# A change to a kernel

A Trainium2 kernel in Tile. Each change is traced through the code before it is run; then its result is given, and at the end why.

## The inputs

The reference program's inputs, by name, type and shape:

~~~text
x: float32 [64, 32, 512]
itok_B_0_15: int32 [64]
itok_B_6_15: int32 [64]
itok_Bx16_0_63: int32 [64, 16]
itok_B_207_1644: int32 [64]
L0_cond_weights: float32 [16, 32, 32]
L1_cond_base_weight: float32 [512, 512]
L1_cond_base_bias: float32 [512]
L1_cond_lora_A_w: float32 [32, 16, 512]
L1_cond_lora_B_w: float32 [32, 512, 16]
L2_cond_Wq: float32 [4096, 512]
L2_cond_Wk: float32 [1024, 512]
L2_cond_Wv: float32 [1024, 512]
L2_cond_Wo: float32 [512, 4096]
L2_cond_q_norm_w: float32 [128]
L2_cond_k_norm_w: float32 [128]
L2_cond_k_cache: float32 [64, 32, 8, 128]
L2_cond_v_cache: float32 [64, 32, 8, 128]
L3_cond_weights: float32 [16, 32, 32]
~~~

## The kernel

This version passes the check below. Parts that the changes do not touch are left out, as marked.

~~~python
import math
from contextlib import ExitStack
import numpy as np
import concourse.bass as bass
import concourse.tile as tile
from concourse import mybir
from concourse._compat import with_exitstack
from concourse.masks import make_identity
F32 = mybir.dt.float32
I32 = mybir.dt.int32
AF = mybir.ActivationFunctionType
ALU = mybir.AluOpType
AX = mybir.AxisListType
PSUM = bass.MemoryType.PSUM
DRAM = bass.MemoryType.DRAM
# ... lines 16 to 23 left out
P = 128
B, S, HID = 64, 32, 512
NT = B * S // P
NB = P // S
NC = HID // P
D = 128
HK, REP = 8, 4
NPAIR = HK // 2
NG = 2
KG = HK // NG
L = 512
LA = L + S
PAGES, PSIZE = 64, 32
NPP = L // PSIZE
# ... lines 38 to 43 left out
CUT = 9 * PSIZE
# ... lines 45 to 71 left out
):
# ... lines 73 to 82 left out
    const = ctx.enter_context(tc.tile_pool(name="const", bufs=1))
    dram = ctx.enter_context(tc.tile_pool(name="dram", bufs=1, space=DRAM))
    wpool = ctx.enter_context(tc.tile_pool(name="weights", bufs=1))
    small = ctx.enter_context(tc.tile_pool(name="small", bufs=4))
# ... lines 87 to 89 left out
    ident = const.tile([P, P], F32, name="ident")
    make_identity(nc, ident)
    def same_batch(pool):
        same = pool.tile([P, P], F32, name="same")
        nc.gpsimd.memset(same, 0.0)
        for j in range(NB):
            nc.gpsimd.memset(same[j * S : (j + 1) * S, j * S : (j + 1) * S], 1.0)
        return same
    lane = const.tile([P, 1], I32, name="lane")
    nc.gpsimd.iota(lane, pattern=[[0, 1]], base=0, channel_multiplier=1)
# ... lines 100 to 105 left out
    lane32_f, lane16_f = lanes("lane32", S), lanes("lane16", RANK)
    def rows_of(pool, name, source, n, size, lanes, times=1.0, first=0.0, tag=None):
        i = pool.tile([P, n], I32, name=name, tag=tag or name)
        for c in range(0, n, 64):
# ... lines 110 to 114 left out
            nc.vector.tensor_scalar(i[:, c : c + m], f[:, :m], times, first, ALU.mult, ALU.add)
        return i
    cond_rows = rows_of(
        const, "cond_rows", ints_sb[:, I_COND : I_COND + NT], NT, S, lane32_f
# ... lines 119 to 123 left out
    def channel_diagonal(pool, same, table, t):
        rows = pool.tile([P, S], F32, name="mix_rows", bufs=2)
        gather(rows, table, cond_rows[:, t : t + 1])
        diag = pool.tile([P, NB, S], F32, name="mix_diag", bufs=4)
        nc.vector.tensor_tensor(
            diag,
            rows.unsqueeze(1).to_broadcast([P, NB, S]),
            same.rearrange("p (j c) -> p j c", j=NB),
            ALU.mult,
        )
        return diag
    w_sb = {}
    def load_kv_weights(g, kind, i, queue=nc.sync):
        if i == 0:
            w_sb[kind] = wpool.tile(
                [P, NC, KG * D], F32, name=f"w{'kv'[kind]}{g}", tag=f"w{kind}"
            )
        queue.dma_start(
# ... lines 142 to 144 left out
    def load_q_weights(g, k, i, queue=nc.sync):
        if i == 0:
            w_sb["q", k] = wpool.tile([P, NC, REP * D], F32, name=f"wq{g}_{k}", tag=f"w{2 + k}")
        part = slice(i * NC // 2, (i + 1) * NC // 2)
        queue.dma_start(out=w_sb["q", k][:, part], in_=wq[KG * g + k][:, part])
    def load_o_weights(k, i, queue=nc.sync):
        if i == 0:
            tag = f"w{(1, 0, 2, 3, 4, 5, 6, 7)[k]}"
            w_sb["o", k] = wpool.tile([P, REP, HID], F32, name=f"wo{k}", tag=tag)
        part = slice(i * REP // 2, (i + 1) * REP // 2)
        queue.dma_start(out=w_sb["o", k][:, part], in_=wo[k][:, part])
    x_dram = [dram.tile([P, HID], F32, name=f"x_{t}") for t in range(NT)]
    xT_dram = [dram.tile([P, NC, P], F32, name=f"xT_{t}") for t in range(NT)]
    xS_dram = [dram.tile([P, 2, NC, P], F32, name=f"xS_{p}") for p in range(NT // 2)]
    rot_dram = [dram.tile([P, 2, 2, D], F32, name=f"rot_{t}") for t in range(NT)]
    kT_dram = [dram.tile([PAGES, D, KG * PSIZE], F32, name=f"kT_{g}") for g in range(NG)]
    v_dram = [dram.tile([PAGES * PSIZE, KG * D], F32, name=f"v_{g}") for g in range(NG)]
    vn_dram = [
# ... lines 163 to 169 stand in the diff
        [dram.tile([P, KG * REP, P], F32, name=f"o_{g}_{t}") for t in range(NT)] for g in range(NG)
    ]
    with ExitStack() as l2:
        proj = ExitStack()
        proj_pool = proj.enter_context(tc.tile_pool(name="proj", bufs=1, side="right"))
        first = ExitStack()
        first_pool = first.enter_context(tc.tile_pool(name="first", bufs=1, side="right"))
        start = ExitStack()
        start_pool = start.enter_context(tc.tile_pool(name="start", bufs=1, side="right"))
        ps_s = l2.enter_context(tc.tile_pool(name="ps_s", bufs=1, space=PSUM))
        ps_t = l2.enter_context(tc.tile_pool(name="ps_t", bufs=1, space=PSUM))
        ps_m = l2.enter_context(tc.tile_pool(name="ps_m", bufs=1, space=PSUM))
        ps_a = first.enter_context(tc.tile_pool(name="ps_a", bufs=1, space=PSUM))
        room = {}
        LAG = 2
        VLAG = LAG + 1
        SLOTS = NB * KG
        steps = [(g, t) for g in range(NG) for t in range(NT)]
        units = [(s, j) for s in range(len(steps)) for j in range(NB)]
        lo, hi = slice(0, NC // 2), slice(NC // 2, NC)
        class Turn:
            def __init__(self, g, c, pool, bufs):
                self.g, self.c, self.pool, self.bufs = g, c, pool, bufs
                self.first = 2 * g * PAGES * PSIZE + c * P
                self.rows = pool.tile([P, 2, 2 * D], F32, name="page_rows", bufs=bufs)
                nc.sync.dma_start(out=self.rows, in_=self.cached(0))
            def cached(self, what):
                return bass.AP(
                    tensor=kv_cache.tensor,
                    offset=kv_cache.offset + self.first * 4 * D + what * 2 * D,
                    ap=[[4 * D, P], [PAGES * PSIZE * 4 * D, 2], [1, 2 * D]],
                )
            def turn(self):
                if self.g:
                    self.ps = ps_t.tile([P, HID], F32, name="pageT_ps", tag="t")
                else:
                    self.ps = ps_s.tile([P, 2 * HID], F32, name="s_ps")
                for k in range(KG):
                    nc.tensor.transpose(
                        self.ps[:, k * P : (k + 1) * P],
                        self.rows[:, k // 2, (k % 2) * D : (k % 2 + 1) * D],
                        ident,
                    )
            def keep(self):
                self.turned = self.rows.rearrange("d i f -> d (i f)").rearrange(
                    "d (p k s) -> d p k s", p=4, k=KG
                )
                nc.scalar.copy(
                    self.turned, self.ps[:, :HID].rearrange("d (k p s) -> d p k s", k=KG, p=4)
                )
            def store(self):
# ... lines 221 to 225 left out
                nc.sync.dma_start(
                    out=kT_dram[self.g][4 * c : 4 * c + 4].rearrange("p d f -> d p f"),
                    in_=self.turned.rearrange("d p k s -> d p (k s)"),
                )
        norm_w = {}
        def angles():
# ... lines 232 to 240 left out
            pos = start_pool.tile([P, NT], F32, name="pos")
            nc.vector.tensor_scalar(
                pos, ints_sb[:, I_POS : I_POS + NT], 1.0, lane32_f, ALU.mult, ALU.add
            )
            n = NT * D // 2
            trig = w_sb["trig"] = wpool.tile([P, 2, NT, D // 2], F32, name="trig", tag="w8")
            first_two = wpool.tile([P, 2, NT, D // 2], F32, name="angles", tag="w6")
# ... lines 248 to 252 left out
            nc.vector.tensor_tensor(
                angle,
                pos.unsqueeze(2).to_broadcast([P, NT, D // 2]),
                freq.unsqueeze(1).to_broadcast([P, NT, D // 2]),
# ... lines 257 to 284 left out
            for name, scale in (("q", -SCALE * ROOT), ("k", ROOT)):
                raw = raw_of[name]
                for what in ("cos", "sin"):
                    norm_w[name, what] = start_pool.tile(
                        [P, 2, D // 2], F32, name=f"{name}_{what}"
# ... lines 290 to 294 left out
        def rotary(t):
            if t < 2:
                step = pair_of[0].steps[t]
                step.rot = {kind: rotary_tile(pair_of[0], kind, t) for kind in "qk"}
# ... lines 299 to 301 left out
            for kind in "qk":
                for i, what in enumerate(("cos", "sin")):
                    nc.vector.tensor_tensor(
                        (step.rot if t < 2 else rot_of[t])[kind][:, i, :].rearrange(
# ... lines 306 to 317 left out
        def store_rotary(t):
            rot = pair_of[0].steps[t].rot if t < 2 else rot_of.pop(t)
            for i, kind in enumerate("qk"):
                nc.sync.dma_start(out=rot_dram[t][:, i], in_=rot[kind])
        class First:
            def __init__(self, t):
                self.t = t
            def load(self):
                t = self.t
                self.x = first_pool.tile([P, HID], F32, name="x_sb", bufs=4)
                nc.sync.dma_start(out=self.x, in_=x[t * P : (t + 1) * P, :])
            def fetch(self):
                self.rows = first_pool.tile([P, S], F32, name="mix_rows", bufs=2)
                gather(self.rows, w0, cond_rows[:, self.t : self.t + 1])
                if self.t:
                    self.fetch_b()
            def fetch_b(self):
                if self.t % 2 == 0:
                    at = slice(self.t // 2, self.t // 2 + 1)
                    lora["b"] = first_pool.tile([P, HID], F32, name="b_rows", bufs=2)
                    gather(lora["b"], lora_b, lora["rows"][:, at])
                self.b_rows = lora["b"]
            def fetch_a(self):
# ... lines 341 to 346 stand in the diff
                    self.rows.unsqueeze(1).to_broadcast([P, NB, S]),
# ... lines 348 to 366 stand in the diff
                    nc.tensor.transpose(
                        self.ps_of_turn[:, c, :], src[:, c * P : (c + 1) * P], ident
                    )
            def turn_a(self):
                self.turn(lora["a"], "aT", "to")
                self.ps_of_a = self.ps_of_turn
            def keep_a(self):
# ... lines 374 to 381 stand in the diff
            def ranks(self):
                self.h = ps_a.tile([P, P], F32, name="h_ps", tag="tx")
                for c in range(NC):
                    nc.tensor.matmul(
                        self.h,
                        lhsT=lora["aT"][:, c, :],
                        rhs=self.xT[:, c, :],
                        start=(c == 0),
                        stop=(c == NC - 1),
                    )
            def own_ranks(self):
                self.hT = first_pool.tile([P, P], F32, name="hT", bufs=2)
                nc.vector.tensor_tensor(self.hT, self.h, lora["mask"][self.t % 2], ALU.mult)
            def linear(self, chunks):
                if chunks[0] == 0:
                    self.ps = ps_a.tile([P, HID], F32, name="l1_ps", tag="l")
                for c in chunks:
                    nc.tensor.matmul(
                        self.ps,
                        lhsT=self.xT[:, c, :] if c < NC else self.hT,
                        rhs=lora["base"][:, c, :] if c < NC else self.b_rows,
                        start=(c == 0),
                        stop=(c == NC),
                    )
            def turn_out(self):
                self.turn(self.x, "x2T", "to")
            def keep_out(self):
                p, i = divmod(self.t, 2)
                pool = first_pool if p or i else proj_pool
                name = "ab"[i]
                self.x2T = pool.tile([P, NC, P], F32, name=f"x_{name}")
                nc.scalar.copy(self.x2T, self.ps_of_turn)
                if (p, i) == (0, 0):
                    pair_of[0].x[name] = self.x2T
            def sums(self):
                p = self.t // 2
                pool = first_pool if p else proj_pool
                a, b = first_of[self.t - 1].x2T, self.x2T
                s = pool.tile([P, NC, P], F32, name="x_12")
                nc.vector.tensor_tensor(s[:, lo], b[:, lo], b[:, hi], ALU.add)
                nc.vector.tensor_tensor(s[:, hi], s[:, lo], a[:, lo], ALU.subtract)
                r = pool.tile([P, NC, P], F32, name="x_34")
# ... lines 424 to 426 left out
                if p == 0:
                    pair_of[0].x["12"], pair_of[0].x["34"] = s, r
            def queue(self):
                return nc.sync if self.t < NT - 3 else nc.gpsimd
            def store_x(self):
                self.queue().dma_start(out=x_dram[self.t], in_=self.x)
            def store(self):
                self.queue().dma_start(out=xT_dram[self.t], in_=self.x2T)
            def store_sums(self):
                for i in (0, 1):
# ... lines 437 to 442 stand in the diff
                mask_i, pattern=[[-RANK, NB], [0, S]], base=-i * P // 2, channel_multiplier=1
            )
            low = first_pool.tile([P, P], F32, name="mask_low", tag="mix_diag", bufs=2)
            mask = first_pool.tile([P, P], F32, name=f"lora_mask{i}")
            nc.vector.tensor_scalar(low, mask_i, 0.0, None, ALU.is_ge)
            nc.vector.tensor_scalar(mask, mask_i, float(RANK), None, ALU.is_lt)
            nc.vector.tensor_tensor(mask, mask, low, ALU.mult)
            return mask
        class Step:
            def __init__(self, s):
                self.g, self.t = steps[s]
                self.rot = {}
        class Pair:
            def __init__(self, i):
                self.g, p = divmod(i, NT // 2)
                self.first = p == 0
                self.last = p == NT // 2 - 1
                self.p = p
                self.x = {}
                self.steps = []
                for j in (0, 1):
                    s = step_of[2 * i + j] = Step(2 * i + j)
                    self.steps.append(s)
            def load(self, name):
# ... lines 467 to 472 left out
                n = NC // 2 if name == "b" else NC
                self.x[name] = proj_pool.tile([P, n, P], F32, name=f"x_{name}2" if name == "b" else f"x_{name}")
                nc.sync.dma_start(out=self.x[name], in_=src)
            def load_rotary(self, kind):
                for i, step in enumerate(self.steps):
                    step.rot[kind] = rotary_tile(self, kind, i)
                    nc.sync.dma_start(
                        out=step.rot[kind], in_=rot_dram[step.t][:, "qk".index(kind)]
                    )
        KV = "kv"
        def block_sum(b, what):
# ... lines 484 to 487 left out
            if what != 3 and w_sb[key, what] is None:
                shape = [P, NC // 2, REP * D] if b == KV else [P, 2, NC // 2, REP * D]
# ... lines 490 to 507 left out
        class Block:
# ... lines 509 to 517 left out
            def __init__(self, pair, b, slots):
                self.pair, self.b, self.slots = pair_of[pair], b, slots
            def project(self, i, c):
                x, half, w = self.ORDER[i]
                if c == 0 and i % 2 and self.slots[2 * i] in range(front + 22, -2):
                    self.ps = ps_s.tile([P, 2 * HID], F32, name="s_ps")[:, :HID]
                elif c == 0:
                    self.ps = ps_m.tile([P, HID], F32, name="proj_ps", tag="m")
                nc.tensor.matmul(
                    self.ps,
# ... lines 528 to 538 left out
            def take(self, i):
# ... lines 540 to 543 left out
                elif i == 1:
                    self.early = self.late if self.b == KV else self.new()
# ... lines 546 to 548 left out
                elif i == 3:
                    if self.b == KV:
                        self.early = self.new()
                    self.v = (self.early if self.b == KV else self.late)[:, 1]
# ... lines 553 to 560 left out
            def store_values(self, i):
                step = self.pair.steps[i]
                nc.sync.dma_start(
                    out=vn_dram[step.g][step.t], in_=self.late[:, i].rearrange("p h d -> p (h d)")
                )
        class Norm:
            def __init__(self, block, i):
                self.block, self.i = block, i
                self.ss = small.tile([P, 2, REP], F32, name="ss")
            def squares(self, half):
                block = self.block
                self.raw = block.late if self.i == 1 else block.early
                sq = proj_pool.tile([P, D], F32, name="sq")
                for h in range(REP):
# ... lines 575 to 577 left out
            def power(self):
                nc.gpsimd.tensor_scalar(self.ss, self.ss, D * EPS, None, ALU.add)
                self.rstd = small.tile([P, 2 * REP], F32, name="rstd")
                nc.gpsimd.tensor_tensor(
                    self.rstd,
                    self.ss.rearrange("p i h -> p (i h)"),
                    minus_half.to_broadcast([P, 2 * REP]),
                    ALU.pow,
                )
            def scale(self):
                raw = self.raw.rearrange("p i h d -> p (i h) d")
                nc.vector.tensor_tensor(
                    raw, raw, self.rstd.unsqueeze(2).to_broadcast([P, 2 * REP, D]), ALU.mult
                )
            def turns(self, what, d):
                if self.i == KV:
                    rot = self.block.pair.rot_k[:, :, what, d]
                    return rot.unsqueeze(2).to_broadcast([P, 2, REP, d.stop - d.start])
                rot = self.block.pair.steps[self.i].rot["q"][:, what, d]
                return rot.unsqueeze(1).to_broadcast([P, 2 * REP, d.stop - d.start])
            def heads(self, x):
                return x if self.i == KV else x.rearrange("p i h d -> p (i h) d")
            def straight(self):
                self.a = proj_pool.tile([P, 2, REP, D], F32, name="rot_a", bufs=2)
                nc.vector.tensor_tensor(
                    self.heads(self.a), self.heads(self.raw), self.turns(0, slice(0, D)), ALU.mult
                )
            def swapped(self):
                self.b = proj_pool.tile([P, 2, REP, D], F32, name="rot_b")
                half = D // 2
                for i in (0, 1):
                    dst, src = [slice(j * half, (j + 1) * half) for j in (i, 1 - i)]
                    nc.vector.tensor_tensor(
                        self.heads(self.b)[..., dst],
                        self.heads(self.raw)[..., src],
# ... lines 613 to 618 left out
            def turn(self):
                self.turned = self.raw.rearrange("p i h d -> p (i h d)").rearrange(
                    "p (c m s) -> p c m s", c=NC, s=S
                )
                nc.vector.transpose(
                    self.turned, self.a.rearrange("p i h (c e) -> p c (i h) e", c=NC)
                )
            def store(self):
                pair = self.block.pair
                for i in (0, 1) if self.i == KV else (self.i,):
                    step = pair.steps[i]
                    if self.i == KV:
# ... lines 631 to 645 stand in the diff
                self.s, self.j = units[u]
                g, t = steps[self.s]
                self.g, self.t = g, t
                b = t * NB + self.j
                self.kT = room["kT"].tile([P, NPP + 1 + KG, KG, PSIZE], F32, name="kT")
                at = b * NC
                for i in range(NPP // NC):
                    _, page = nc.values_load_multi_w_load_instructions(
                        table[i * S : i * S + 1, at : at + NC],
                        engines=[SP],
                        min_val=0,
# ... lines 657 to 659 left out
                    for c in range(NC):
                        nc.sync.dma_start(
                            out=self.kT[:, c * (NPP // NC) + i].rearrange("p k s -> p (k s)"),
# ... lines 663 to 665 left out
            def fetch_values(self):
                at = slice(self.b * NC + len(self.v), self.b * NC + len(self.v) + 1)
                v = room["v"].tile([P, KG * D], F32, name="v_sb", bufs=8)
                gather(v, v_dram[self.g][:, :], v_rows[:, at])
                self.v.append(v)
            def mask(self):
                self.pen = room["attn"].tile([P, LA], F32, name="pen")
                nc.gpsimd.tensor_scalar(
                    self.pen, key_f, seq_f[:, self.b : self.b + 1], BIG, ALU.is_ge, ALU.mult
                )
            def fetch_new(self):
                self.v_new = room["v"].tile([P, D], F32, name="v_new", bufs=NB)
                nc.sync.dma_start(
                    out=self.v_new,
                    in_=vn_dram[self.g][self.t][self.j * S : (self.j + 1) * S, :].rearrange(
                        "s (k d) -> k s d", k=KG
# ... lines 682 to 690 stand in the diff
                self.sm, self.total, self.pT = {}, {}, {}
            def scores(self, k):
                q = self.kT[:, NPP + 1 + k].rearrange("p h s -> p (h s)")
                ps = ps_s.tile([P, 2 * HID], F32, name="s_ps")
                last_scores[:] = [ps]
                first, n1 = HID - CUT, CUT // PSIZE
                nc.tensor.matmul(
                    ps[:, first:HID], lhsT=q, rhs=self.kT[:, :n1, k, :], start=True, stop=True
                )
                nc.tensor.matmul(
                    ps[:, HID : first + LA], lhsT=q, rhs=self.kT[:, n1 : NPP + 1, k, :], start=True, stop=True
                )
                sm = self.sm[k] = room["attn"].tile([P, LA], F32, name="sm", bufs=3)
                top = small.tile([P, 1], F32, name="top")
                nc.vector.tensor_tensor_reduce(
                    out=sm,
                    in0=ps[:, first : first + LA],
# ... lines 708 to 715 left out
                nc.scalar.activation(sm, sm, AF.Exp, bias=top, scale=-1.0, accum_out=total)
# ... lines 717 to 722 left out
            def flip_new(self):
                if last_scores:
                    ps = last_scores.pop()[:, :P]
                else:
                    ps = ps_s.tile([P, 2 * HID], F32, name="s_ps")[:, :P]
                nc.tensor.transpose(ps, self.new.rearrange("p k s -> p (k s)"), ident)
                self.pT_new = room["attn"].tile([P, P], F32, name="pT_new", bufs=NB)
                nc.scalar.copy(self.pT_new, ps)
            def flip(self, k):
                ps = ps_t.tile([P, NC, P], F32, name="pT_ps", tag="t")
                for c in range(NC):
                    nc.tensor.transpose(ps[:, c, :], self.sm[k][:, c * P : (c + 1) * P], ident)
                pT = self.pT[k] = room["attn"].tile([P, NC, P], F32, name="pT")
                nc.vector.tensor_copy(pT, ps)
            def values(self, k, chunks):
                if self.j == 0 and chunks[0] == 0:
                    o_of[self.s, k] = room["o"].tile([P, NB, P], F32, name="o_ps", tag=f"o{k}")
# ... lines 740 to 748 left out
            def values_new(self):
                for k in range(KG):
                    rows_k = slice(k * S, (k + 1) * S)
                    nc.tensor.matmul(
                        o_of[self.s, k][:, self.j, :],
                        lhsT=self.v_new[rows_k, :],
                        rhs=self.pT_new[rows_k, :],
                        start=False,
                        stop=(self.j == NB - 1),
                        skip_group_check=True,
                    )
        def finish(s, k, copy):
            o_ps = o_of.pop((s, k))
            if s == len(steps) - 1 and k == KG - 1:
# ... lines 763 to 769 stand in the diff
                o_ps.rearrange("p j (h s) -> p h j s", h=REP),
# ... lines 771 to 778 stand in the diff
        def at(slot, where, do, *args):
            plan.setdefault((slot, where), []).append((do, args))
        def run(slot, where):
            for do, args in plan.pop((slot, where), ()):
                do(*args)
        step_of, pair_of, unit_of, turn_of, first_of = {}, {}, {}, {}, {}
        o_of, oT_of, rot_of = {}, {}, {}
        pieces = []
        busy = {}
        ROOM = 2.0
        COST = {"scale": 1.2, "straight": 1.2, "swapped": 1.3, "turn": 1.2}
        NEXT = {"scale": "straight", "straight": "swapped", "swapped": "turn"}
        def norm_piece(slot):
            for piece in pieces:
                ready, norm, name = piece
                if ready <= slot and busy.get(slot, 0) + COST[name] <= ROOM:
                    break
            else:
                return
            busy[slot] = busy.get(slot, 0) + COST[name]
            getattr(norm, name)()
# ... lines 800 to 806 stand in the diff
                at(slot + 1, "take", norm.sum)
            pieces[at_piece] = (slot + 2 * later, norm, NEXT[name])
        def begin_norm(slot, norm):
            at(slot + 1, "power", norm.power)
            pieces.append((slot + 2, norm, "scale"))
        def begin_block(pair, b, slots):
            block = Block(pair, b, slots)
            norms = [Norm(block, KV)] if b == KV else [Norm(block, 0), Norm(block, 1)]
            for i in range(7):
                for c in (0, 1):
                    at(slots[2 * i + c], "pe", block.project, i, c)
                last = slots[2 * i + 1]
                at(last, "act" if i == 0 else "take" if last < 0 else "dve", block.take, i)
                if b == KV:
                    squares = {4: (0, 0), 5: (0, 1)}.get(i)
                    if i in (1, 6):
                        at(last, "store", block.store_values, i // 5)
                else:
                    squares = {1: (0, 0), 4: (0, 1), 5: (1, 1), 6: (1, 0)}.get(i)
                if squares:
                    norm = norms[squares[0]]
                    at(last, "act", norm.squares, squares[1])
                    if i == (5 if b == KV else (4, 6)[squares[0]]):
                        at(last, "pe", begin_norm, last, norm)
                busy[last] = busy.get(last, 0) + 0.7 * (0, 1, 1, 1, 1, 2, 1)[i]
        def call(table, key, name, *args):
            getattr(table[key], name)(*args)
# ... lines 834 to 846 stand in the diff
                        at(home + w, "store", make, pair_of, i + 1, Pair, i + 1)
                    at(home + w, "store", call, pair_of, i + 1, "load", name)
            if i == 0:
                at(home + 4, "store", call, pair_of, 0, "load", "b")
            if i:
                at(home + 2, "fetch", call, pair_of, i, "load_rotary", "k")
                at(home + 9, "fetch", call, pair_of, i, "load_rotary", "q")
            for b, slots in (
                (KV, (0, 0, 1, 2, 3, 3, 4, 5, 6, 6, 7, 8, 9, 9)),
                (0, (10, 11, 12, 12, 13, 14, 15, 15, 16, 17, 18, 18, 19, 20)),
                (1, (21, 21, 22, 23, 24, 24, 25, 26, 27, 27, 28, 29, 30, 30)),
            ):
                slots = [home + w for w in slots]
                at(slots[0], "fetch", begin_block, i, b, slots)
# ... lines 861 to 876 left out
            if p == NT // 2 - 1:
                if g == NG - 1:
                    loads = [(load_o_weights, k) for k in range(2 * KG)]
                else:
                    loads = [(load_kv_weights, g + 1, k) for k in (1, 0)]
                    loads += [(load_q_weights, g + 1, k) for k in range(KG)]
                if g == NG - 1:
                    places = (
                        (7, 8), (11, 12), (16, 18), (20, 21), (23, 25), (36, 38), (27, 29), (24, 26)
                    )
                else:
                    places = ((3, 4), (9, 10), (14, 15), (21, 22), (25, 26), (32, 33))
                for slots, load in zip(places, loads):
                    for j, w in enumerate(slots):
# ... lines 891 to 897 stand in the diff
            f = [first_of, t]
            at(home - 5 if t > 1 else begin, "fetch", make, *f, First, t)
            at(home - 4 if t > 1 else begin, "fetch", call, *f, "load")
            at(max(begin, home - 4) if t > 1 else begin, "pool", call, *f, "fetch")
            if t % 2 == 0:
# ... lines 903 to 911 stand in the diff
                turned.reverse()
                products.reverse()
# ... lines 914 to 920 stand in the diff
            at(home + 2, "pe", call, *f, "linear", (3, 4))
            at(home + 2, "power", call, *f, "add")
            at(home + 3, "store", call, *f, "store_x")
            at(home + 3, "turn", call, *f, "turn_out")
            at(home + 3, "keep", call, *f, "keep_out")
            at(home + 4, "store", call, *f, "store")
# ... lines 927 to 944 stand in the diff
            home = front + 6 + max(c - 1, 0) * 10 // NT
# ... lines 946 to 957 stand in the diff
        def early_tile(name):
            pool, tag = (wpool, "w8") if name == "a11" else (o_pools[0], "a11" if name == "s3" else name)
            early[name] = pool.tile([P, KG * REP, P], F32, name="o_in", tag=tag)
        def fetch_o(name, i):
            if i == 0:
                early_tile(name)
            part = slice(i * KG * REP // 2, (i + 1) * KG * REP // 2)
            g, t = int(name[2]) - 1, int(name[1]) - 1
            nc.gpsimd.dma_start(out=early[name][:, part], in_=o_dram[g][t][:, part])
        def early_sum(dst, a, b, op, i):
            if dst not in early:
                early_tile(dst)
            part = slice(i * KG * REP // 2, (i + 1) * KG * REP // 2)
            dst, a, b = [early[name][:, part] for name in (dst, a, b)]
# ... lines 972 to 975 left out
        def early_product(name, operand, group, half, i):
# ... lines 977 to 979 left out
            nc.tensor.matmul(
                early[name][:, : HID // 2],
                lhsT=early[operand][:, i, :],
                rhs=w_sb["o", group * KG + i // REP][:, i % REP, columns],
                start=(i == 0),
                stop=(i == KG * REP - 1),
            )
        def early_keep(name):
            ps = early[name]
            tag = {"p1": "w9", "p2": "w10", "p7": "w11"}[name]
            early[name] = wpool.tile([P, HID // 2], F32, name=name, tag=tag)
            nc.scalar.copy(early[name], ps[:, : HID // 2])
        home = n - 33
# ... lines 993 to 997 left out
        ):
            for i, w in enumerate(slots):
                at(home + w, "store", fetch_o, name, i)
# ... lines 1001 to 1004 left out
        ):
            for i in range(KG * REP):
                at(home + begins + i * over // (KG * REP), "pe", early_product, *what, i)
# ... lines 1008 to 1018 left out
        def slot(i):
            run(i, "fetch")
            run(i, "pool")
            new, k = None, i % KG
            if 0 <= i < n:
                new = unit_of[i // KG]
                new.scores(k)
            old = unit_of[(i - VLAG) // KG] if i >= VLAG else None
            if old:
                old.values((i - VLAG) % KG, (0, 1))
            turned = unit_of[(i - LAG) // KG] if LAG <= i < n + LAG else None
            if turned:
                turned.flip((i - LAG) % KG)
            if old:
                old.values((i - VLAG) % KG, (2, 3))
            if turned and (i - LAG) % KG == KG - 1:
                turned.flip_new()
            if new:
                new.divide(k)
            if old and (i - VLAG) % SLOTS == SLOTS - 1:
                for u in range(old.u - NB + 1, old.u + 1):
                    unit_of[u].values_new()
                for c in range(KG):
                    last = old.s == len(steps) - 1
# ... lines 1043 to 1045 left out
                    at(behind + 1, "store", store, old.s, c)
# ... lines 1047 to 1049 left out
            run(i, "late")
            run(i, "power")
            norm_piece(i)
            run(i, "turn")
            if i >= 0:
                run(i, "dve")
            norm_piece(i)
            norm_piece(i)
            run(i, "dve")
            run(i, "keep")
            run(i, "act")
# ... lines 1061 to 1066 stand in the diff
                    out=adapt_sb[i * P // 2 : (i + 1) * P // 2, :],
                    in_=bass.AP(
                        tensor=ints.tensor,
                        offset=ints.offset + I_ADAPT + i,
                        ap=[[2 * N_INT, P // 2], [2, NT // 2]],
                    ),
# ... lines 1073 to 1098 stand in the diff
                    nc.vector.tensor_copy(key_f, key_i)
                    nc.vector.memset(key_f[:, L:], -BIG)
                    v_rows = rows_of(const, "v_rows", table, B * NC, PSIZE, lane32_f)
# ... lines 1102 to 1108 stand in the diff
                    room["pages"] = pages.enter_context(
                        tc.tile_pool(name="pages", bufs=1, side="right")
                    )
                    room["v"] = l2.enter_context(tc.tile_pool(name="v", bufs=2))
                    room["attn"] = l2.enter_context(tc.tile_pool(name="attn", bufs=2))
                    room["o"] = l2.enter_context(tc.tile_pool(name="ps_o", bufs=1, space=PSUM))
                if i == SLOTS * NT + 8:
                    pages.close()
                if i == n - 27:
                    assert not pieces
                    proj.close()
                    o_pools.append(
                        ctx.enter_context(tc.tile_pool(name="o_first", bufs=1, side="right"))
                    )
                slot(i)
            run(n + VLAG, "store")
        assert not plan and not pieces, plan
        assert next(more, "end") == "end"
    with ExitStack() as l3:
        sums = l3.enter_context(tc.tile_pool(name="sums", bufs=1))
        pool = l3.enter_context(tc.tile_pool(name="out", bufs=1))
        psum = l3.enter_context(tc.tile_pool(name="out_ps", bufs=2, space=PSUM))
        HALF = HID // 2
        def block(g, half):
            cols = slice(half * HALF, (half + 1) * HALF)
            return [w_sb["o", KG * g + k][:, :, cols] for k in range(KG)]
        def new_block(name):
            w = sums.tile([P, KG, REP, HALF], F32, name=name)
# ... lines 1137 to 1140 left out
        def product(o, w):
            ps = psum.tile([P, HID], F32, name="out_ps", tag="p", bufs=6)
            for i in range(KG * REP):
                nc.tensor.matmul(
                    ps[:, :HALF],
                    lhsT=o[:, i, :],
                    rhs=w[i // REP][:, i % REP, :],
                    start=(i == 0),
                    stop=(i == KG * REP - 1),
                )
            return ps[:, :HALF]
        def add(dst, a, b):
            nc.vector.tensor_tensor(dst, a, b, ALU.add)
        w11, w_3, w21, w22 = block(0, 0), block(0, 1), block(1, 0), block(1, 1)
        lo, hi = slice(0, HALF), slice(HALF, HID)
        def mixed(t, x3, diag):
            ps = psum.tile([P, HID], F32, name="mix_ps")
            nc.tensor.matmul(
                ps, lhsT=diag.rearrange("p j c -> p (j c)"), rhs=x3, start=True, stop=True
            )
            y = pool.tile([P, HID], F32, name="y", bufs=2)
            add(y, ps, x3)
            nc.sync.dma_start(out=out[t * P : (t + 1) * P, :], in_=y)
        same = same_batch(pool)
        with tc.manual_schedule(engines=ENGINES):
            waiting = []
            for pair in range(NT // 2):
                t = 2 * pair
                names = ("a11", "a12", "a21", "a22")
                if pair:
                    a11, a12, a21, a22 = [
                        (pool if pair % 2 and name < "a2" else o_pools[0]).tile(
                            [P, KG * REP, P], F32, name="o_in", tag=name
# ... lines 1174 to 1180 left out
                x3 = [pool.tile([P, HID], F32, name="x3", bufs=4) for _ in (0, 1)]
                for i in (0, 1):
                    nc.sync.dma_start(out=x3[i], in_=x_dram[t + i])
                if pair:
# ... lines 1185 to 1187 left out
                    s3 = wpool.tile([P, KG * REP, P], F32, name="s3", tag="w8")
# ... lines 1189 to 1220 left out
                diag = [channel_diagonal(pool, same, w3, t + i) for i in (0, 1)]
                p_4 = product(a22, w_4)
                add(x3[1][:, lo], p_4, x3[1][:, lo])
                waiting = [(t + i, x3[i], diag[i]) for i in (0, 1)]
# ... lines 1225 to 1246 left out
):
# ... lines 1248 to 1250 left out
        return np.repeat(np.asarray(v).reshape(NT, NB).T, S, axis=0)
# ... lines 1252 to 1294 left out
    args.append(nc.dram_tensor("out", (B * S, HID), F32, kind="ExternalOutput").ap())
# ... lines 1296 to 1299 left out
~~~

## The check

Each version is built for the chip and then run in the instruction-level simulator with its race detector on. The run must end, and the outputs must be finite and agree with the reference within bounds. A version can fail by a data race, a semaphore race, a deadlock, NaN or inf, wrong values, a read of memory that it has not written, or a refusal by the build. The simulator fills memory that was never written with NaN and refuses most reads of bytes that still belong to an earlier tile. Tile gives a tile its slot at its first write; tiles of one tag take their slots in the order in which the code first writes them, while other ready work may be reordered; a deadlock over slots is found when the kernel is built.

## Change 1, to the kernel above

~~~diff
--- before.py
+++ after.py
@@ -163,7 +163,7 @@
         [dram.tile([P, KG * D], F32, name=f"vn_{g}_{t}") for t in range(NT)] for g in range(NG)
     ]
     qk_dram = [
-        [dram.tile([NB, D, (1 + KG) * P], F32, name=f"qk_{g}_{t}") for t in range(NT)]
+        [dram.tile([P, NC, (1 + KG) * P], F32, name=f"qk_{g}_{t}") for t in range(NT)]
         for g in range(NG)
     ]
     o_dram = [
@@ -341,6 +341,7 @@
                 lora["a"] = first_pool.tile([P, HID], F32, name="a_rows")
                 gather(lora["a"], lora_a, lora["rows"][:, self.t // 2 : self.t // 2 + 1])
             def diagonal(self):
+                nc.vector.tensor_tensor(self.rows, self.rows, lora["eye"], ALU.add)
                 self.diag = first_pool.tile([P, NB, S], F32, name="mix_diag", tag="mix_diag", bufs=2)
                 nc.vector.tensor_tensor(
                     self.diag,
@@ -348,19 +349,8 @@
                     same.rearrange("p (j c) -> p j c", j=NB),
                     ALU.mult,
                 )
-            def mix(self):
-                self.ps = ps_a.tile([P, HID], F32, name="mix_ps", tag="mix")
-                nc.tensor.matmul(
-                    self.ps,
-                    lhsT=self.diag.rearrange("p j c -> p (j c)"),
-                    rhs=self.x,
-                    start=True,
-                    stop=True,
-                )
             def add(self):
-                nc.vector.tensor_tensor(self.x, self.ps, self.x, ALU.add)
-            def bias(self):
-                nc.gpsimd.tensor_tensor(self.x, self.x, lora["bias"], ALU.add)
+                nc.vector.tensor_tensor(self.x, self.ps, lora["bias"], ALU.add)
             def turn(self, src, name, tag):
                 self.ps_of_turn = ps_a.tile([P, NC, P], F32, name=f"{name}_ps", tag=tag)
                 for c in range(NC):
@@ -374,8 +364,15 @@
                 lora["aT"] = first_pool.tile([P, NC, P], F32, name="aT")
                 nc.scalar.copy(lora["aT"], self.ps_of_a)
             def turn_x(self):
-                self.turn(self.x, "x1T", "tx")
-                self.ps_of_x = self.ps_of_turn
+                self.ps_of_x = ps_a.tile([P, NC, P], F32, name="x1T_ps", tag="mix")
+                for c in range(NC):
+                    nc.tensor.matmul(
+                        self.ps_of_x[:, c, :],
+                        lhsT=self.x[:, c * P : (c + 1) * P],
+                        rhs=self.diag.rearrange("p j c -> p (j c)"),
+                        start=True,
+                        stop=True,
+                    )
             def keep_x(self):
                 self.xT = first_pool.tile([P, NC, P], F32, name="x1T", bufs=2)
                 nc.scalar.copy(self.xT, self.ps_of_x)
@@ -437,6 +434,16 @@
                     self.queue().dma_start(out=xS_dram[self.t // 2][:, i], in_=self.s[i])
         lora = {}
         last_scores = []
+        def with_identity():
+            lora["eye"] = first_pool.tile([P, S], F32, name="eye")
+            nc.vector.tensor_tensor(lora["eye"], ident[:, :S], ident[:, S : 2 * S], ALU.add)
+            for j in range(2, NB):
+                nc.vector.tensor_tensor(
+                    lora["eye"], lora["eye"], ident[:, j * S : (j + 1) * S], ALU.add
+                )
+        def base_chunk(c):
+            part = lora["base"][:, c, c * P : (c + 1) * P]
+            nc.vector.tensor_tensor(part, part, ident, ALU.add)
         def own_ranks(i):
             mask_i = first_pool.tile([P, P], I32, name="mask_i")
             nc.gpsimd.iota(
@@ -631,15 +638,10 @@
                         heads, first, n = slice(i * REP, (i + 1) * REP), 0, P
                     else:
                         heads, first, n = slice(0, 2 * REP), (1 + 2 * self.block.b) * P, 2 * P
-                    for j in range(NB):
-                        nc.sync.dma_start(
-                            out=qk_dram[step.g][step.t][j][:, first : first + n].rearrange(
-                                "(c e) f -> e c f", c=NC
-                            ),
-                            in_=self.turned[j * S : (j + 1) * S, :, heads, :].rearrange(
-                                "e c m s -> e c (m s)"
-                            ),
-                        )
+                    nc.sync.dma_start(
+                        out=qk_dram[step.g][step.t][:, :, first : first + n],
+                        in_=self.turned[:, :, heads, :].rearrange("p c m s -> p c (m s)"),
+                    )
         class Unit:
             def __init__(self, u):
                 self.u = u
@@ -682,9 +684,11 @@
                     ),
                 )
             def fetch_heads(self):
-                nc.sync.dma_start(
-                    out=self.kT[:, NPP:].rearrange("p n k s -> p (n k s)"),
-                    in_=qk_dram[self.g][self.t][self.j],
+                nc.gpsimd.dma_start(
+                    out=self.kT[:, NPP:].rearrange("d n k s -> d (n k s)"),
+                    in_=qk_dram[self.g][self.t][self.j * S : (self.j + 1) * S].rearrange(
+                        "e c f -> c e f"
+                    ),
                 )
             def begin(self):
                 self.new = room["attn"].tile([P, KG, S], F32, name="p_new")
@@ -763,7 +767,7 @@
                 oT = room["kT"].tile([P, NPP + 1 + KG, KG, PSIZE], F32, name="kT")[:, :REP]
                 oT = oT.rearrange("p h k s -> p h (k s)")
             else:
-                oT = room["attn"].tile([P, REP, P], F32, name="oT", bufs=3)
+                oT = room["attn"].tile([P, REP, P], F32, name="oT", bufs=4)
             oT_of[s, k] = oT
             copy(
                 oT.rearrange("p h (j s) -> p h j s", j=NB),
@@ -771,8 +775,7 @@
             )
         def store(s, k):
             g, t = steps[s]
-            queue = nc.sync if k < 2 and s < len(steps) - 3 else nc.gpsimd
-            queue.dma_start(
+            nc.gpsimd.dma_start(
                 out=o_dram[g][t][:, k * REP : (k + 1) * REP], in_=oT_of.pop((s, k))
             )
         plan = {}
@@ -800,7 +803,7 @@
             at_piece = pieces.index(piece)
             if name == "turn":
                 pieces.pop(at_piece)
-                at(slot, "store", norm.store)
+                at(slot + 1, "fetch", norm.store); print("STORE", slot+1, norm.i, norm.block.b)
                 return
             later = name == "swapped"
             if later:
@@ -834,13 +837,13 @@
         def make(table, key, what, *args, **kw):
             table[key] = what(*args, **kw)
         WINDOW = 2 * SLOTS
-        AHEAD = 6
+        AHEAD = 7
         n_pairs = len(steps) // 2
         for i in range(n_pairs):
             home = WINDOW * (i - 1) - AHEAD
             g, p = divmod(i, NT // 2)
             if i == 0:
-                at(home - 10, "fetch", make, pair_of, 0, Pair, 0)
+                at(home - 9, "fetch", make, pair_of, 0, Pair, 0)
             for w, name in ((23, "a"), (26, "12"), (29, "34"), (30, "b")):
                 if i + 1 < n_pairs:
                     if name == "a":
@@ -891,7 +894,7 @@
                         at(home + w, "store", *load, j, nc.gpsimd)
         n = KG * len(units)
         front = -WINDOW - AHEAD
-        begin = front - 10
+        begin = front - 9
         ready = front + 27
         for t in range(NT):
             home = front - 6 + 2 * t
@@ -903,9 +906,7 @@
                 at(home - 3 if t else begin, "pool", call, *f, "fetch_a")
                 if t == 0:
                     at(begin, "pool", call, *f, "fetch_b")
-            at(home - 2, "power", call, *f, "diagonal")
-            at(home - 1, "pe" if 0 < t < 4 else "late", call, *f, "mix")
-            at(home - 1, "power", call, *f, "add")
+            at(home - 1, "power", call, *f, "diagonal")
             turned = [name for name in "ax" if name == "x" or t % 2 == 0]
             products = [("ranks",), ("linear", (0, 1, 2))]
             if t == 0:
@@ -914,7 +915,6 @@
             for name in turned:
                 at(home, "turn", call, *f, f"turn_{name}")
                 at(home, "keep", call, *f, f"keep_{name}")
-            at(home + 1, "pool", call, *f, "bias")
             for product in products:
                 at(home + 1, "late", call, *f, *product)
             at(home + 1, "power", call, *f, "own_ranks")
@@ -927,18 +927,18 @@
             if t % 2:
                 at(home + 4, "dve", call, *f, "sums")
                 at(home + 5, "store", call, *f, "store_sums")
-            home = SLOTS * t + 9
+            home = SLOTS * t + 4
             at(home - 6, "fetch", lambda t: make(turn_of, t, Turn, 1, t, room["pages"], 1), t)
             at(home, "turn", call, turn_of, t, "turn")
             at(home, "keep", call, turn_of, t, "keep")
             at(home + 1, "store", call, turn_of, t, "store")
         for c in range(NT):
-            home = front + 6 + c if c > 3 else begin + 3 + c
+            home = front + 6 + c if c > 3 else begin + 4 + c
             key = -1 - c
             at(home - 3 if c > 3 else begin, "fetch", make, turn_of, key, Turn, 0, c, start_pool, 5)
-            where = "turn" if c > 3 else "pe" if c else "late"
+            where = "turn" if c > 3 else "pe"
             at(home, where, call, turn_of, key, "turn")
-            if 0 < c < 4:
+            if c < 4:
                 plan[home, where].insert(0, plan[home, where].pop())
             at(home, "keep", call, turn_of, key, "keep")
             at(home + 1, "store", call, turn_of, key, "store")
@@ -946,12 +946,12 @@
             at(home, "dve", rotary, c)
             at(home, "store", store_rotary, c)
         for u in range(len(units)):
-            at(KG * (u - 1) if u > 1 else ready + 3 * u, "fetch", make, unit_of, u, Unit, u)
+            at(KG * (u - 2) + 1 if u > 2 else ready + 3 * u, "fetch", make, unit_of, u, Unit, u)
             at(KG * (u - 1) + 1 if u else -2, "pool", call, unit_of, u, "mask")
             for c in range(NC):
                 at(KG * u - 2 + c, "pool", call, unit_of, u, "fetch_values")
             at(u // NB * SLOTS + 4 + 3 * (u % NB), "fetch", call, unit_of, u, "fetch_new")
-            at(KG * u - 2, "fetch", call, unit_of, u, "fetch_heads")
+            at(KG * u - 4, "fetch", call, unit_of, u, "fetch_heads")
             at(KG * u - 2, "act", call, unit_of, u, "begin")
         early = {}
         o_pools = []
@@ -1061,6 +1061,10 @@
             run(i, "store")
         same = same_batch(first_pool)
         with tc.manual_schedule(engines=ENGINES):
+            lora["base"] = first_pool.tile([P, NC, HID], F32, name="base_sb")
+            for c in range(NC):
+                nc.scalar.dma_start(out=lora["base"][:, c, :], in_=base_w[:, c, :])
+            with_identity()
             adapt_sb = first_pool.tile([P, NT // 2], I32, name="adapt_sb")
             for i in (0, 1):
                 nc.sync.dma_start(
@@ -1073,26 +1077,26 @@
                 )
             nc.sync.dma_start(out=table, in_=ints[:, I_TABLE:])
             lora["rows"] = rows_of(first_pool, "lora_rows", adapt_sb, NT // 2, RANK, lane16_f)
-            lora["base"] = first_pool.tile([P, NC, HID], F32, name="base_sb")
             lora["bias"] = first_pool.tile([P, HID], F32, name="bias_sb")
             slot(begin)
             more = angles()
             next(more)
-            nc.gpsimd.dma_start(out=lora["base"], in_=base_w)
             nc.gpsimd.dma_start(out=lora["bias"], in_=across(base_b, HID))
             for i in range(begin + 3, begin + 15):
                 for _ in range(1 + (begin + 5 < i < begin + 11)):
                     at(i, "store", next, more, None)
             for j in (0, 1):
-                at(begin + 5, "store", load_kv_weights, 0, 1, j)
-                at(begin + 6, "store", load_kv_weights, 0, 0, j)
+                at(begin + 4, "store", load_kv_weights, 0, 1, j)
+                at(begin + 5, "store", load_kv_weights, 0, 0, j)
             for c in range(2 * KG):
-                at(begin + 9 + c, "store", load_q_weights, 0, c // 2, c % 2)
+                at(begin + 8 + c, "store", load_q_weights, 0, c // 2, c % 2)
             for i in range(begin + 1, begin + 11):
                 slot(i)
                 if i == begin + 2:
                     lora["mask"] = [own_ranks(0), own_ranks(1)]
-                if i == begin + 9:
+                    for c in range(NC):
+                        base_chunk(c)
+                if i == begin + 8:
                     nc.vector.tensor_copy(seq_f, ints_sb[:, I_SEQ : I_SEQ + B])
                     key_i = wpool.tile([P, LA], I32, name="key_i", tag="w9")
                     nc.gpsimd.iota(key_i, pattern=[[1, LA]], base=0, channel_multiplier=0)
@@ -1102,7 +1106,7 @@
             for i in range(begin + 11, n + VLAG):
                 if i == ready - 1:
                     start.close()
-                    room["kT"] = l2.enter_context(tc.tile_pool(name="kT", bufs=2))
+                    room["kT"] = l2.enter_context(tc.tile_pool(name="kT", bufs=3))
                 if i == -2:
                     first.close()
                     pages = ExitStack()
~~~

### Trace

**Step 1. The hunks in order.**
- `qk_dram` becomes `[P, NC, 5*P]` instead of `[NB, D, 5*P]`.
- `diagonal` adds `lora["eye"]` into `rows`. `mix` and `bias` go. `add` becomes `ps + bias`.
- `turn_x` becomes four matmuls of `x` against `diag`, PSUM tag `mix`.
- `with_identity` and `base_chunk` are new.
- `Norm.store` issues one DMA per step. `fetch_heads` moves to gpsimd.
- `oT` bufs go from 3 to 4. `store(s, k)` is always on gpsimd.
- `norm.store` moves from `(slot, "store")` to `(slot + 1, "fetch")`, with a print.
- `AHEAD` goes from 6 to 7, so `front` is -39 and `begin` stays -48. Startup places shift.
- `Turn`, `Unit` and `fetch_heads` places move; `fetch_heads` goes from `KG*u - 2` to `KG*u - 4`.
- `base` loads on scalar in four parts. The `kT` pool goes from 2 to 3 bufs.

**Step 2. Mix algebra.** `eye[p, c]` sums `ident[p, j*32+c]` over j, so it is 1 where p % 32 = c. `(rows + eye) * same` is the old diagonal plus I. `turn_x` gives out[m, n] = sum over p of x[p, c*128+m] * D[p, n], the transpose of D.T @ x. That equals the old mixed x, transposed. The identity added to `base[:, c, c*P:(c+1)*P]` supplies the residual x1, and `add` supplies the bias. The algebra agrees.

**Step 3. PSUM of `turn_x`.** The tile is 4*128*4 = 2048 bytes, one bank. Each matmul has `start=True, stop=True`. The Trainium skill's page on PSUM says that `first_mm` clears bits over the bank and not data, and nothing here accumulates across the four, so all four column ranges survive. Banks are `ps_s` 2, `ps_t` 1, `ps_m` 1 and tags mix, to, tx, l: 8 in all.

**Step 4. Who writes `eye`, `base` and the masks first?** `with_identity()` and the scalar DMAs stand before `slot(begin)`. `home` for t = 0 is -45; `diagonal` runs at -46, `turn_x` at -45, the first `linear` at -44. `base_chunk` and the masks run after slot -46. Writers precede readers.

**Step 5. Tag `mix_diag`, 2 bufs.** The order is diag0, low0, low1, diag1. diag0 is held until `turn_x` at -45. low0 ends with its mask multiply, before low1 on the same vector stream, so low1 can take its slot. diag1 is at -44. `mix_rows` has 2 bufs: rows2 is fetched at -45, after diag0 read rows0 at -46. No cycle appears.

**Step 6. `base` and `Turn` places.** The early Turns c = 0..3 run at -44..-41, with rows allocated at -48, four of 5 bufs. c = 15 turns at -18 and stores at -17; `start.close()` comes at `ready - 1` = -13. These fit.

**Step 7. Layout of `qk_dram`.** `turned` is `[p, c, m, s]` with p = j*32+e. The load takes rows j*32..j*32+31 and gives `c e f`, so destination partition c*32+e gets channel c*32+e, as before. There are 4*32*640 elements on the source and 128*640 on the destination. `fetch_new` has the same pairing of a three-dimensional source and a two-dimensional tile. Indices agree.

**Step 8. `kT` lifetime with 3 bufs.** Units 0, 1, 2 are made at -12, -9, -6; unit 3 at 4*1+1 = 5. Unit 0 is last read by `scores` at slot 3, so its slot is free in time. `fetch_heads` of unit 3 is at 8, after 5. The pool grows by 21*128*4 = 10752 bytes; the total cannot be formed from the printed lines.

**Step 9. Is every part of `qk_dram[0][0]` stored before unit 0 fetches it?** The read is `at(KG * u - 4, "fetch", ... "fetch_heads")`: slot -4 for u = 0, covering all 640 columns. Columns 384..639 come from block b = 1, norm 0 of pair 0, as `first = (1 + 2*1)*P` and n = 256.

Pair 0 has `home` = -39. Block 1 slots are (21,21,22,23,24,24,25,26,27,27,28,29,30,30). `begin_norm` for norm 0 stands at i = 4, last = 27, slot -12, so "scale" is ready at -10.

Busy from this block is 0.7 at -16, -15, -13 and -12, 1.4 at -10 and 0.7 at -9.

**Step 10. Do earlier pieces delay it?** Block 0 norm 0: scale -20, straight -19, swapped -18, turn -16. On the same entries, block 0 norm 1: ready -17, scale -17, straight -15, swapped -14, turn -12. On these entries both are gone by -11.

**Step 11. Block 1 norm 0.**
- Slot -10: 1.4 + 1.2 = 2.6 > `ROOM` 2.0, blocked.
- Slot -9: 0.7 + 1.2 = 1.9, scale, on the printed entries.
- Slot -8: straight, 1.2; swapped would make 2.5.
- Slot -7: swapped, and `slot + 2 * later` makes "turn" ready at -5.
- Slot -6: norm 1 takes scale.
- Slot -5: norm 0 is first in the list and turns, on the printed entries.

The store is then put with `at(slot + 1, "fetch", norm.store)`, key (-4, "fetch") on the printed entries. Anything extra in `busy` on unseen lines could only make this later.

**Step 12. Order inside (-4, "fetch").** `at` appends with `setdefault(...).append`. `fetch_heads` of unit 0 was entered while the plan was built, before any slot ran; `norm.store` is appended during slot -5 at the earliest. `run` goes through the list in order, so `fetch_heads` is issued first. Tile's dependencies follow this order: the load cannot wait on a store traced after it, and the store is ordered behind the load instead. Columns 384..639 of rows 0..31 have no writer at the load.

Against the old numbers: on the printed entries `home` -38 gives turn at -4 and store at (-4, "store"), with the fetch at -2. That was safe; the load's move to -4 removes the margin.

**Step 13. A middle trip.** Pair 1 has `home` = -7, everything shifted by 32: the earliest store is at (28, "fetch") and `fetch_heads` of u = 8 is at 4*8-4 = 28, again entered first. The fault recurs for first units. Unit 1 fetches at 0, after the store.

**Step 14. Remaining places.** `store` on gpsimd keeps the data dependence on `oT`. The print has no effect on the kernel.

**Step 15. Weighing.** The algebra, banks and layout hold. The certain fault is unit 0's load of never-written columns of `qk_dram[0][0]`. It does not depend on schedule, as the trace order itself is wrong. NaN in the scores would be its consequence, so the forecast is a read of unwritten memory, with NaN as the second possibility.

Verdict before the run: it reads memory that it has not written, or goes out of bounds (chance of passing: 6 in 100).

### Result

The version produced NaN or inf.

~~~text
NonfiniteError: qk_0_0_184 has 32768 nan elements, 40%
~~~

## Trying a fix

Steps 9 to 12 found this. In qk_0_0_184, unit 0 reads 32 * 4 * 640 = 81920 elements; columns 384..639 give 32 * 4 * 256 = 32768, the message's 40%. Step 13's repetition needs the same cure, so `fetch_heads` moves for every unit.

~~~diff
--- before.py
+++ after.py
@@ -952,5 +952,5 @@
                 at(KG * u - 2 + c, "pool", call, unit_of, u, "fetch_values")
             at(u // NB * SLOTS + 4 + 3 * (u % NB), "fetch", call, unit_of, u, "fetch_new")
-            at(KG * u - 4, "fetch", call, unit_of, u, "fetch_heads")
+            at(KG * u - 2, "pool", call, unit_of, u, "fetch_heads")
             at(KG * u - 2, "act", call, unit_of, u, "begin")
         early = {}
~~~

Unit 0's load comes at (-2, "pool"), after the store, which the printed `busy` entries put at (-4, "fetch"), and still before `scores` at 0. A turn as late as -3 would be stored in time, because "pool" follows "fetch". On the printed `busy` entries the same margin repeats every 32 slots. No tile or byte is added, and Unit creation still precedes the load. Left-out `busy` entries and an unrelated fault hidden by this early stop remain the risks. Chance of passing: 83 in 100.

The patched version passed the check.

The run confirms that unit 0's load at (-2, "pool") follows every store it needs; the patched version was not run on a chip. This cures the order, though the pass does not show which part of the move was needed. It gives up the two-slot lead for all units, where only each pair's first is traced as late; gpsimd still loads. That the margin repeats every 32 slots rests on left-out `busy` lines.

## Why change 1 failed

The rule comes from the code: `run` performs the entries of one key in list order, for (-4, "fetch") the order `at` appended them, and the dependencies that Tile derives make a load wait only on writes traced before it. The first kernel was protected by its store in a slot before its load at -2. A chip would be harmed too: the program itself loads before it stores, so unit 0 would take whatever the DRAM held as its queries for `k` = 2 and 3 (not run).

The trace in hindsight. The forecast was right about the cause. Steps 9 to 12 decided it. The event showed as NaN in the never-written DRAM bytes, which step 15 ranked second.

Wrong in step 15 is the ranking, "a read of unwritten memory, with NaN as the second possibility": the simulator fills never-written memory with NaN, and the message reports that NaN at the `qk_0_0` tile itself.

The recounted busy values, the slots of steps 10 and 11 and the 10752 bytes of step 8 hold on the printed lines. Step 11 leaned on unseen lines for `busy`. The share in the message settles that one 256-column part of unit 0's rows was missing. The slots of steps 10 and 11 single out the last such part, since block 0's columns 128..383 were stored much earlier. Step 13's second case, unit 8 at 28, agrees with the code but was not reached; the patched version loads it at (30, "pool"), behind a store traced at (28, "fetch").

To carry over. When a change moves a store and its load to new slots of a plan run in insertion order, compute the last store's slot through the busy budget and compare it with the load's, including who was appended first when both fall on one key.
